# A change to a kernel

A Trainium2 kernel in raw Bass. Each change is traced through the code before it is run; then its result is given, and at the end why.

## The inputs

The reference program's inputs, by name, type and shape:

~~~text
x: float32 [16, 256, 256]
ctx_1024: float32 [16, 256, 256]
L0_xattn_gamma_media: float32 [256]
L0_xattn_beta_media: float32 [256]
L0_xattn_gamma_lat: float32 [256]
L0_xattn_beta_lat: float32 [256]
L0_xattn_Wq: float32 [256, 1024]
L0_xattn_bq: float32 [1024]
L0_xattn_Wkv: float32 [256, 2048]
L0_xattn_bkv: float32 [2048]
L0_xattn_Wo: float32 [1024, 256]
L0_xattn_bo: float32 [256]
L0_ffn_W1: float32 [1024, 256]
L0_ffn_b1: float32 [1024]
L0_ffn_W2: float32 [256, 1024]
L0_ffn_b2: float32 [256]
L0_ffn_scale: float32 []
L1_xattn_Wq_w: float32 [256, 256]
L1_xattn_Wq_b: float32 [256]
L1_xattn_Wk_w: float32 [256, 256]
L1_xattn_Wk_b: float32 [256]
L1_xattn_Wv_w: float32 [256, 256]
L1_xattn_Wv_b: float32 [256]
L1_ffn_Wg: float32 [8, 256, 256]
L1_ffn_Wu: float32 [8, 256, 256]
L1_ffn_Wd: float32 [8, 256, 256]
L1_ffn_Wr: float32 [256, 8]
L1_ffn_temperature: float32 [1]
~~~

## The kernel

This version passes the check below. Parts that the changes do not touch are left out, as marked.

~~~python
import concourse.bass as bass
from concourse import mybir
from contextlib import ExitStack
from dataclasses import dataclass
from typing import Any, Callable
F32 = mybir.dt.float32
F32R = mybir.dt.float32r
ACT = mybir.ActivationFunctionType
ALU = mybir.AluOpType
AX = mybir.AxisListType
P = 128
B = 16
S = 256
D = 256
# ... lines 15 to 17 left out
def f32(ap):
    return ap.bitcast(F32)
class Region:
    def __init__(self, nc, start, size):
        self.nc, self.start, self.top, self.end = nc, start, start, start + size
    def over(self):
        return Region(self.nc, self.start, self.end - self.start)
    def put(self, name, shape, dt=F32, raw=False, odd=None):
        size = 4
        for n in shape[1:]:
            size *= n
        if odd is not None:
            self.top = (self.top - 64 * odd + 127) // 128 * 128 + 64 * odd
        assert self.top + size <= self.end, (name, self.top + size - self.end)
        t = self.nc.alloc_sbuf_tensor_at(name, shape, dt, offset=self.top)
        r = self.nc.alloc_sbuf_tensor_at(name + "_raw", shape, F32, offset=self.top) if raw else None
        self.top += (size + 31) // 32 * 32
# ... lines 35 to 44 stand in the diff
            start += size
@dataclass
class Beside:
    early: Callable
# ... lines 49 to 63 left out
class Order:
    def __init__(self, names, first, before=None, step=0, turn=None):
        self.names, self.first, self.before = names, first, before
        self.step, self.turn = step, turn
# ... lines 68 to 71 left out
    def done(self, name, i):
        if name in self.names[:i]:
            return self.at(len(self.names[:i]) - 1 - self.names[:i][::-1].index(name)) + 1
        back = self.before.index_from_end(name)
        return self.at(-back) + 1
    def index_from_end(self, name):
        return self.names[::-1].index(name) + 1
def latent_attention(nc, ctx, mem, x, ctx_in, x1, g_media, b_media, g_lat, b_lat, Wq, bq, Wkv, bkv, Wo, bo):
    H = 8
    DH = Wq.shape[1] // H
    INNER = H * DH
    KT = 2 * ST
    SK = KT * P
    QSCALE = float(DH) ** -0.5
    RING = 4
    HALF = INNER // 2
    def slot(h, prev, nxt):
# ... lines 89 to 99 left out
        return out + [("T", h, 0), ("T", h, 1)]
    def last_slot(h):
# ... lines 102 to 110 left out
        return out + [("T", h, 0), ("T", h, 1)]
# ... lines 112 to 123 left out
    last = Order(turn_fills(True, False) + [("O", H - 1)], tail_first, Order(loop_names, 0))
    def sem(name):
        return ctx.enter_context(nc.semaphore("a_" + name))
    of = mem.of
    low = of["small"]
# ... lines 129 to 163 left out
    PARTS = ("V0", "K0", "Q0", "V1", "K1", "Q1", "O0", "O1")
    w_in = {part: sem(f"w_in_{part}") for part in PARTS}
    affine_in, c_small, bo_in = sem("affine_in"), sem("c_small"), sem("bo_in")
    consts = sem("consts")
    w_hi, w_lo, bq_ready = sem("w_hi"), sem("w_lo"), sem("bq_ready")
    ring_full, ring_hi, ring_lo = sem("ring_full"), sem("ring_hi"), sem("ring_lo")
    in_x, in_c, in_res = sem("in_x"), sem("in_c"), sem("in_res")
    dve_step, pool_step, took = sem("dve_step"), sem("pool_step"), sem("took")
    var_ready, rstd_ready = sem("var_ready"), sem("rstd_ready")
    ln_ready, lnT_ready, aff_ready, kv_ready = sem("ln_ready"), sem("lnT_ready"), sem("aff_ready"), sem("kv_ready")
    kv_hi = sem("kv_hi")
    sim_full, max_ready, exp_done, inv_ready, prob_ready = (
        sem(n) for n in ("sim_full", "max_ready", "exp_done", "inv_ready", "prob_ready"))
    wo_full, res_ready, x1_ready, x1_out = sem("wo_full"), sem("res_ready"), sem("x1_ready"), sem("x1_out")
# ... lines 178 to 197 left out
    def sync(sp, other):
        def load(part):
# ... lines 200 to 205 left out
            sp.dma_start(weight_part(part)[0], w).then_inc(w_in[part], 16)
# ... lines 207 to 240 left out
    def gpsimd(pool, other):
        def take(s, value):
            pool.wait_ge(s, value)
            pool.sem_inc(took, 1)
# ... lines 245 to 247 left out
        nc.gpsimd.affine_select(out=ident[:], in_=ident[:], compare_op=ALU.not_equal, fill=1.0, base=0,
                                pattern=[[-1, P]], channel_multiplier=1).then_inc(consts, 1)
# ... lines 250 to 260 left out
        def bias_residual(b, prev):
# ... lines 262 to 264 left out
            nc.gpsimd.tensor_tensor(x_res[:], x_res[:], bo_b[:].unsqueeze(1).to_broadcast([P, ST, D]),
                                    ALU.add).then_inc(res_ready, 1)
# ... lines 267 to 289 left out
    def scalar(act, other):
# ... lines 291 to 297 left out
        def weights_high(part):
            act.wait_ge(w_in[part], 16)
            raw, high, _ = weight_part(part)
            nc.scalar.activation(high, raw, ACT.Copy, scale=QSCALE if part[0] == "Q" else 1.0).then_inc(w_hi, 1)
# ... lines 302 to 308 left out
        nc.scalar.activation(bq_s[:], bq_raw[:], ACT.Copy, scale=QSCALE).then_inc(bq_ready, 1)
        act.wait_ge(bq_ready, 1)
        def high_half(order, i):
# ... lines 312 to 323 left out
            elif name[0] == "V":
                nc.scalar.activation(vh[h // KT][:, h % KT, :], bank[:], ACT.Copy).then_inc(ring_hi, 1)
            elif name[0] == "T":
                nc.scalar.activation(pth[:, :, name[2] * P:(name[2] + 1) * P],
                                     bank[:].rearrange("p (k q) -> p k q", k=KT), ACT.Copy).then_inc(ring_hi, 1)
# ... lines 329 to 372 left out
    def vector(dve, other):
        def take(s, value):
            dve.wait_ge(s, value)
            dve.sem_inc(took, 1)
        def norm_stats(b, k):
            src = (c_in, x_in, x_ln)[k]
# ... lines 379 to 389 left out
        def norm_apply(b, k):
            src, dst = ((c_in, c_ln), (x_in, x_ln), (x_ln, x_ln2))[k]
# ... lines 392 to 421 left out
        def low_half(order, i):
# ... lines 423 to 426 left out
            if name[0] == "K":
                nc.vector.scalar_tensor_tensor(ktl[:, h % 2], bank[:], bkv_s[:, 0, h:h + 1], f32(kth[:, h % 2]),
                                               ALU.add, ALU.subtract).then_inc(ring_lo, 1)
# ... lines 430 to 438 left out
            elif name[0] == "T":
                cols = slice(name[2] * P, (name[2] + 1) * P)
                nc.vector.tensor_tensor(ptl[:, :, cols], bank[:].rearrange("p (k q) -> p k q", k=KT),
                                        f32(pth[:, :, cols]), ALU.subtract).then_inc(ring_lo, 1)
            else:
                nc.vector.scalar_tensor_tensor(otl[:, h], bank[:, 0:S], bkv_s[:, 1, h:h + 1], f32(oth[:, h]),
                                               ALU.add, ALU.subtract).then_inc(ring_lo, 1)
# ... lines 446 to 457 left out
        def residual(b):
# ... lines 459 to 461 left out
            nc.vector.tensor_tensor(x_out[:].rearrange("p t d -> p (t d)"), ps_x[:],
                                    x_res[:].rearrange("p t d -> p (t d)"), ALU.add).then_inc(x1_ready, 1)
# ... lines 464 to 517 left out
    def tensor(pe, other):
# ... lines 519 to 542 left out
        def fill(order, i, b):
# ... lines 544 to 548 left out
            if name[0] == "K":
                cols = slice(h * DH, (h + 1) * DH)
                last = product(bank[:], range(DC), lambda c: wkh[:, c, cols], lambda c: wkl[:, c, cols],
                               lambda c: kvh[:, c, :], lambda c: kvl[:, c, :])
            elif name[0] == "Q":
                for j in range(2):
                    cols = slice((2 * h + j) * DH, (2 * h + j + 1) * DH)
                    last = product(bank[:, j * S:(j + 1) * S], range(DC), lambda c: wqh[:, c, cols],
                                   lambda c: wql[:, c, cols], lambda c: kvh[:, c, S:], lambda c: kvl[:, c, S:])
            elif name[0] == "V":
                rows = slice(h % KT * P, (h % KT + 1) * P)
                cols = slice(h // KT * HALF, (h // KT + 1) * HALF)
                last = product(bank[:], range(DC), lambda c: kvh[:, c, rows], lambda c: kvl[:, c, rows],
                               lambda c: wvh[:, c, cols], lambda c: wvl[:, c, cols])
            elif name[0] == "T":
# ... lines 564 to 568 left out
            else:
                pe.wait_ge(ring_lo, order.done(("T", h, ST - 1), i))
                cols = slice(h % KT * DH, (h % KT + 1) * DH)
                last = product(bank[:, 0:S], range(KT), lambda k: vh[h // KT][:, k, cols],
                               lambda k: vl[h // KT][:, k, cols], lambda k: pth[:, k, :], lambda k: ptl[:, k, :])
            last.then_inc(ring_full, 1)
        def project_out(b, order, i, t):
            if t == 0:
                pe.wait_ge(ring_lo, order.done(("O", H - 1), i))
            q = slice(t * P, (t + 1) * P)
# ... lines 579 to 582 left out
        pe.wait_ge(consts, 1)
# ... lines 584 to 625 left out
    def fill_count(h, name):
        at = sum(len(last_slot(k)) for k in range(h))
        return last.at(at + last.names[at:].index(name)) + 1
    names = ("consts", "kv_ready", "x1_ready", "x1_out", "ring_full", "ring_lo", "sim_full", "exp_done", "wo_full", "took")
    sems = dict(zip(names, (consts, kv_ready, x1_ready, x1_out, ring_full, ring_lo, sim_full, exp_done, wo_full, took)))
    return FirstHalf(sync, gpsimd, scalar, vector, tensor, ident, mhalf, (ring, sim, ps_c, ps_x), sems, fill_count)
# ... lines 632 to 638 stand in the diff
    A4 = D // NL
    GOLDEN_CENTER = 1.0 / 2.718281828459045
    GOLDEN_LOWER = 0.5 - 0.2876820724517809
    GOLDEN_UPPER = 0.5
    QSCALE = float(D) ** -0.5
    BANK = {("H", 0): 0, ("H", 1): 1, ("H", 2): 2, ("H", 3): 3, "Y0": 0, "Y1": 1, "V": 2, "B": 0,
            "Q": 1, "S": 3, "T": 0, "A": 2, "O": 1, "C": 3, "R": 0}
    def sem(name):
        return ctx.enter_context(nc.semaphore("b_" + name))
    of = {name: region if name == "low" else region.over() for name, region in mem.of.items()}
    def put(region, name, shape, dt=F32, raw=False, odd=None):
        return of[region].put("b_" + name, shape, dt, raw, odd)
    w1h, (w1_raw, w1l) = put("low", "w1h", [P, DC, HID], F32R, odd=1), put(
        "low", "w1l", [P, DC, HID], F32R, raw=True, odd=1)
# ... lines 653 to 659 stand in the diff
    row_eps, row_rstd = put("low", "row_eps", [ROWS, 1]), put("low", "row_rstd", [ROWS, 1])
    b2_b, bv_b = put("low", "b2_b", [P, D]), put("low", "bv_b", [P, D])
    b1_s = put("low", "b1_s", [P, HC])
    bqk_raw, bqk = put("low", "bqk_raw", [P, 2, DC]), put("low", "bqk", [P, 2, DC, 2], F32R)
# ... lines 664 to 667 left out
    index = put("low", "index", [P, E])
# ... lines 669 to 672 left out
    x1_s, ln = put("inputs", "x1_s", [P, ST, D]), put("inputs", "ln", [P, ST, D])
    xth, xtl = (put("inputs", n, [P, DC, S], F32R, odd=0) for n in ("xth", "xtl"))
    gel = [put("inputs", "gel", [P, ST * S])[:]]
    pr = put("inputs", "pr", [P, ST, S])
    gel.append(pr[:].rearrange("p t s -> p (t s)"))
    x2_s = put("inputs", "x2_s", [P, ST, D])
    HROW = S + 16
    hh, hl = (put("w_values", n, [P, HC, HROW], F32R, odd=0) for n in ("hh", "hl"))
    Q, V, PT = (slice(n, n + 3, 2) for n in (1, 4, 5))
    mh, (wk_raw, ml) = put("w_queries", "mh", [P, DC, D], F32R, odd=1), put("w_queries", "ml", [P, DC, D], F32R, raw=True,
                                                                        odd=1)
    wvh, (wv_raw, wvl) = put("w_queries", "wvh", [P, DC, D], F32R, odd=1), put(
        "w_queries", "wvl", [P, DC, D], F32R, raw=True, odd=1)
    cth, (wq_raw, ctl) = put("w_queries", "cth", [P, DC, S], F32R, odd=0), put(
        "w_queries", "ctl", [P, DC, S], F32R, raw=True, odd=0)
    once = {"K": (wk_raw, mh, ml), "Q": (wq_raw, cth, ctl), "V": (wv_raw, wvh, wvl)}
    v_b, rt = put("w_queries", "v_b", [P, D]), put("w_queries", "rt", [P, S])
    wr = put("w_queries", "wr", [P, DC, P], F32R)
# ... lines 691 to 704 left out
        raw, low = put(HOME[e], f"wel{e}", [P, 3, DC, D], F32R, raw=True, odd=1)
# ... lines 706 to 711 left out
    OWN = {("H", 0): ps_c, ("H", 1): ps_x, ("H", 2): ps_c, ("H", 3): ps_x, "Y0": ps_c, "Y1": ps_x, "A": ps_c,
           "M": ps_c, "UV": ps_x, "B": ps_x, "V": ps_c, "Q": ps_x, "S": ps_c, "T": ps_x, "O": ps_x}
    def bank(n, name):
        return OWN[name] if isinstance(n, int) and n == 0 and name in OWN else ring[BANK[name]]
    small_in = sem("small_in")
    w1_in, w2_in, wqkv_in = sem("w1_in"), sem("w2_in"), sem("wqkv_in")
    expert_in = [sem(f"expert_in{e}") for e in range(E)]
    warm_hi, warm_lo = sem("warm_hi"), sem("warm_lo")
# ... lines 720 to 727 stand in the diff
    consts = sem("consts")
    def of_each(what, names):
        return {n: sem(f"{what}_{n if isinstance(n, str) else n[0] + str(n[1])}") for n in names}
    full = of_each("full", [n for n in BANK if n not in ("Y0", "Y1")])
    hi = of_each("hi", [n for n in BANK if n not in ("Y0", "Y1", "O")])
    lo = of_each("lo", [n for n in BANK if n not in ("Y0", "Y1")])
    x1_in, x1_biased, x2_ready, x2_biased = (sem(n) for n in ("x1_in", "x1_biased", "x2_ready", "x2_biased"))
    y_full = sem("y_full")
    ct_in, ct_hi, ct_lo = sem("ct_in"), sem("ct_hi"), sem("ct_lo")
    stats_ready, var_ready, rstd_ready, ln_ready, veps_ready = (
        {w: sem(f"{n}_{w}") for w in "ABC"}
        for n in ("stats_ready", "var_ready", "rstd_ready", "ln_ready", "veps_ready"))
    gel_ready, max_ready = sem("gel_ready"), sem("max_ready")
    gate_full, up_full, silu_done, he_ready, he_hi, he_lo, down_full, acc_ready = (
        sem(n) for n in ("gate_full", "up_full", "silu_done", "he_ready", "he_hi", "he_lo", "down_full", "acc_ready"))
    sig_ready, dist_ready, exps_ready, wts_ready = (
        sem(n) for n in ("sig_ready", "dist_ready", "exps_ready", "wts_ready"))
    route_step = sem("route_step")
    took = first.sems["took"]
    out_done = sem("out_done")
# ... lines 748 to 756 left out
    def w2_rows(tile):
        return tile[:, 0:W2ROW * HC].rearrange("p (c z) -> p c z", z=W2ROW)[:, :, 0:D]
    def w_piece(w, q, tile):
# ... lines 760 to 762 left out
        return w2_rows(tile).rearrange("p (m two) d -> p two m d", two=2)[:, a, :, b * 2 * A4:(b + 1) * 2 * A4]
    W = {"1": (w1_raw, w1h, w1l), "2": (w2_raw, w2h, w2l)}
    def rank_one(w, q, k):
        a, b = divmod(q, 2)
# ... lines 767 to 773 stand in the diff
    WARM_AT = {2: 0, 3: 1, 4: 2, 5: 2, 6: 3, 7: 4}
    def warm_in(slot):
        return [e for e, s in WARM_AT.items() if s == slot]
    x1_t = x1.rearrange("b (t p) d -> b p t d", p=P)
    out_t = out.rearrange("b (t p) d -> b p t d", p=P)
    x1_r = x1.rearrange("b (g r) d -> b g r d", r=ROWS)[:, 0]
    z_t, z_two = z, z.rearrange("b (r two) d -> b two r d", two=2)
    ct_t = ctxT.rearrange("b (c p) s -> b p c s", p=P)
    def sync(sp):
        def take(s, value):
            sp.wait_ge(s, value)
            sp.sem_inc(took, 1)
        def rows_load(n):
# ... lines 787 to 794 stand in the diff
            for c in range(DC):
                sp.dma_start(odd_raw[:, c, :], z_two[n, 1][:, c * P:(c + 1) * P].rearrange("r p -> p r"),
                             allow_slow_non_contiguous=True).then_inc(spread_in, 16)
# ... lines 798 to 800 left out
        def early(h):
            for dst, src in ((b1_s[:], b1), (bqk_raw[:, 0, :], bq), (bqk_raw[:, 1, :], bk)):
                sp.dma_start(dst, src).then_inc(small_in, 16)
            for dst, src in ((b2_b, b2), (bv_b, bv)):
                sp.dma_start(dst[:], src.to_broadcast([P, D])).then_inc(small_in, 16)
            sp.dma_start(lscale[:], scale.to_broadcast([P, 1])).then_inc(small_in, 16)
# ... lines 807 to 813 left out
        def beside(h, done):
# ... lines 815 to 819 left out
            if done == "input":
                take(lo["H", 2], 1)
# ... lines 822 to 825 left out
                take(x2_ready, 1)
# ... lines 827 to 832 left out
                sp.wait_ge(first.sems["ring_full"], first.fill_count(7, ("T", 7, 1)))
# ... lines 834 to 841 left out
        def rest():
            sp.sem_inc(out_done, 16)
            def turn(t, chain, more, more2, warm):
                if more2:
                    rows_load(t + 2)
                if more:
                    take(ct_lo, t + 1)
                    sp.dma_start(ct_raw[:], ct_t[t + 1]).then_inc(ct_in, 16)
                    take(x2_ready, t + 1)
                    sp.dma_start(x1_s[:], x1_t[t + 1]).then_inc(x1_in, 16)
                if more2:
                    rows_spread(t + 2)
                take(acc_ready, t * E + 2)
# ... lines 855 to 858 left out
    def gpsimd(pool):
        def take(s, value):
            pool.wait_ge(s, value)
            pool.sem_inc(took, 1)
        def rstd_of(n, w):
            take(var_ready[w], n + 1)
            nc.gpsimd.tensor_scalar(veps[:], mv[:, :, 1], EPS, 1.0, ALU.add, ALU.mult).then_inc(veps_ready[w], 1)
            pool.wait_ge(veps_ready[w], n + 1)
            nc.gpsimd.tensor_tensor(rstd[:], veps[:], mhalf[:], ALU.pow).then_inc(rstd_ready[w], 1)
        def bias_x1(n):
            pool.wait_ge(ln_ready["A"], n + 1)
            nc.gpsimd.tensor_tensor(x1_s[:], x1_s[:], b2_b[:].unsqueeze(1).to_broadcast([P, ST, D]), ALU.add)\
                .then_inc(x1_biased, 1)
        def bias_x2(n):
            pool.wait_ge(ln_ready["B"], n + 1)
            nc.gpsimd.tensor_tensor(x2_s[:], x2_s[:], bv_b[:].unsqueeze(1).to_broadcast([P, ST, D]),
                                    ALU.add).then_inc(x2_biased, 1)
# ... lines 876 to 879 left out
        def rows_rstd(n):
            take(row_step, n * 2 + 2)
            nc.gpsimd.tensor_scalar(row_eps[:], row_mv[:, 1:2], EPS, 1.0, ALU.add, ALU.mult).then_inc(row_rstd_step, 1)
            pool.wait_ge(row_rstd_step, n * 2 + 1)
            nc.gpsimd.tensor_tensor(row_rstd[:], row_eps[:], mhalf[0:ROWS, 0:1], ALU.pow).then_inc(row_rstd_step, 1)
        def odd_scaled(n):
            take(spread_in, n * 48 + 48)
            nc.gpsimd.tensor_scalar(odd[:], odd_raw[:], lscale, 1.0, ALU.mult, ALU.mult).then_inc(odd_ready, 1)
            take(odd_ready, n + 1)
        def update(n, w, q):
            if n > 0:
                take(full["H", 3] if w == "1" else y_full, n if w == "1" else n * ST)
            for k in range(2):
                part, row, by = rank_one(w, q, k)
                last = nc.gpsimd.tensor_scalar(part, row, by, 1.0, ALU.mult, ALU.mult)
            last.then_inc(w_made[w], 1)
# ... lines 896 to 907 stand in the diff
            nc.gpsimd.tensor_tensor(low, raw, f32(high), ALU.subtract).then_inc(w_lo[w], 1)
        def expert_low(e):
            for j in range(3):
                pool.wait_ge(warm_hi, 3 * e + 3)
                pool.wait_ge(warm_lo, 3 * e + j)
                raw, dh, dl = expert_piece(e, j)
                nc.gpsimd.tensor_tensor(dl, raw, f32(dh), ALU.subtract).then_inc(warm_lo, 1)
# ... lines 915 to 921 stand in the diff
        def ahead(h):
            if h == 1:
                rows_rstd(0)
            if h == 3:
                odd_scaled(0)
                update(0, "1", 0)
                update(0, "1", 1)
            if h == 4:
                update(0, "1", 2)
                update(0, "1", 3)
                weights_added(0, "1")
            if h == 5:
                rows_rstd(1)
                update(0, "2", 0)
                update(0, "2", 1)
            if h == 6:
                update(0, "2", 2)
                update(0, "2", 3)
                weights_added(0, "2")
            if h == 7:
                weight_low(0, "1", 0)
                weight_low(0, "1", 1)
        def beside(h, done):
            if (h, done) == (0, "begin"):
                rstd_of(0, "A")
            if (h, done) == (0, "probs"):
                weight_low(0, "1", 2)
                weight_low(0, "1", 3)
                bias_x1(0)
            if (h, done) == (1, "probs"):
                for q in range(4):
                    weight_low(0, "2", q)
            if (h, done) == (2, "probs"):
                odd_scaled(1)
            if (h, done) == (3, "probs"):
                pool.wait_ge(first.sems["ring_full"], first.fill_count(2, ("Q", 3)))
                nc.gpsimd.memset(f32(wr[:]), 0.0).then_inc(consts, 1)
                pool.wait_ge(w_ready, 4)
                pool.wait_ge(consts, 2)
                nc.gpsimd.tensor_copy(wr[:, :, 0:2 * E].rearrange("p c (z e) -> p c z e", z=2), f32(wr_two[:]))\
                    .then_inc(consts, 1)
                pool.wait_ge(full["H", 3], 1)
                nc.gpsimd.tensor_copy(bk_wide, f32(bqk[:, 1]).unsqueeze(3).to_broadcast([P, DC, 2, P]))\
                    .then_inc(consts, 1)
                update(1, "1", 0)
                update(1, "1", 1)
            if (h, done) == (4, "begin"):
                rstd_of(0, "B")
            if (h, done) == (4, "probs"):
# ... lines 971 to 974 left out
                update(1, "1", 2)
                update(1, "1", 3)
                weights_added(1, "1")
                update(1, "2", 0)
            if (h, done) == (5, "probs"):
                bias_x1(1)
                for q in range(1, 4):
                    update(1, "2", q)
                weights_added(1, "2")
            if (h, done) == (6, "probs"):
                rows_rstd(2)
            if (h, done) == (7, "probs"):
                rstd_of(0, "C")
                for q in range(4):
                    weight_low(1, "1", q)
        def rest():
            def turn(t, chain, more, more2, warm):
                if more:
                    odd_scaled(t + 1)
# ... lines 994 to 1015 stand in the diff
        def update(n, w, q):
            act.wait_ge(odd_ready, n + 1)
            if w == "1":
                act.wait_ge(full["H", 3], n)
            else:
                act.wait_ge(y_full, n * ST)
            for k in range(2):
                part, row, by = rank_one(w, q, k)
# ... lines 1024 to 1032 stand in the diff
            nc.scalar.activation(high[:], raw[:], ACT.Copy).then_inc(wqkv_hi, 1)
        def folded_high():
            act.wait_ge(m_full, 2)
            nc.scalar.activation(mh[:], halves(OWN["M"]), ACT.Copy, scale=QSCALE).then_inc(wqkv_hi, 1)
# ... lines 1037 to 1042 left out
        def expert_high(e, j):
            act.wait_ge(expert_in[e], 3 * 16)
            raw, high, _ = expert_piece(e, j)
            nc.scalar.activation(high, raw, ACT.Copy).then_inc(warm_hi, 1)
        def context_high(t):
            act.wait_ge(ct_in, t * 16 + 16)
            raw = gel[0].rearrange("p (c s) -> p c s", c=DC) if isinstance(t, int) and t == 0 else ct_raw[:]
            nc.scalar.activation(cth[:], raw, ACT.Copy).then_inc(ct_hi, 1)
# ... lines 1051 to 1053 left out
        def hidden_high(i, e):
            act.wait_ge(he_ready, i * E + e + 1)
            nc.scalar.activation(heh[:, e % 2].rearrange("p c s -> p (c s)"), act_e[:, e % 2, :], ACT.Copy)\
                .then_inc(he_hi, 1)
        def gelu_high(t, n):
# ... lines 1059 to 1066 left out
            act.wait_ge(gel_ready, t * (HC // 2) + n + 1)
            nc.scalar.activation(hh[:, 2 * n:2 * n + 2, 0:S], gel[n % 2].rearrange("p (c s) -> p c s", c=2),
                                 ACT.Copy).then_inc(hi["H", n], 1)
        def copy_high(n, name, dst):
            act.wait_ge(full[name], n + 1)
            nc.scalar.activation(dst, halves(bank(n, name)), ACT.Copy).then_inc(hi[name], 1)
# ... lines 1073 to 1089 left out
        def r_copy(t):
            act.wait_ge(full["R"], 2 * t + 1)
            nc.scalar.activation(rt[:], ring[BANK["R"]][:, 0:S], ACT.Copy).then_inc(hi["R"], 1)
        def tanh_high(t):
            act.wait_ge(lo["R"], t + 1)
            nc.scalar.activation(sig[:], dist[:], ACT.Tanh, scale=thalf[:, 0:1]).then_inc(hi["R"], 1)
        def routing_exps(t):
            act.wait_ge(dist_ready, t + 1)
            nc.scalar.activation(wz[:], dist[:], ACT.Exp, scale=-1.0 / 0.1).then_inc(exps_ready, 1)
            nc.scalar.activation(fb[:], dist[:], ACT.Exp, scale=-1.0 / 0.3).then_inc(exps_ready, 1)
        def early(h):
            if h == 7:
                act.wait_ge(small_in, 16 * 8)
# ... lines 1103 to 1108 stand in the diff
        def beside(h, done):
            if (h, done) == (0, ("V", 5)):
                act.wait_ge(w_ready, 4)
                copy_high(0, "A", xth[:])
                for q in range(4):
                    weight_high(0, "2", q)
# ... lines 1115 to 1118 left out
            if (h, done) == (1, ("T", 1, 1)):
# ... lines 1120 to 1124 left out
            if (h, done) == (3, ("T", 3, 1)):
# ... lines 1126 to 1132 left out
            if (h, done) == (4, ("T", 4, 1)):
# ... lines 1134 to 1138 left out
            if (h, done) == (5, ("T", 5, 1)):
                softmax_exps(0)
            if (h, done) == (6, ("O", 5)):
                copy_high(0, "T", hh[:, PT, 0:S])
# ... lines 1143 to 1148 stand in the diff
                for j in range(3):
                    expert_high(0, j)
            if (h, done) == (8, ("O", 7)):
                for q in range(4):
                    weight_high(1, "2", q)
# ... lines 1154 to 1160 left out
        def rest():
            def turn(t, chain, more, more2, warm):
                i = t - 1
                def experts(slot):
                    for e in warm_in(slot) if warm else ():
# ... lines 1166 to 1177 left out
                experts(1)
                silu(i, 2)
                if chain:
                    context_high(t)
# ... lines 1182 to 1200 stand in the diff
                    row_shift_sums(t)
# ... lines 1202 to 1236 stand in the diff
                    weight_high(t + 1, "2", 2)
                    weight_high(t + 1, "2", 3)
                if chain:
                    tanh_high(t)
            sections_of(act, turn)
        return Beside(early, ahead, beside, rest)
    def vector(dve):
        def take(s, value):
            dve.wait_ge(s, value)
            dve.sem_inc(took, 1)
        def norm_stats(n, w, src):
            for k in range(ST):
                last = nc.vector.bn_stats(stats[:, k, :], src[:, k, :])
            last.then_inc(stats_ready[w], 1)
            take(stats_ready[w], n + 1)
# ... lines 1252 to 1254 left out
        def norm_apply(n, w, src):
            dve.wait_ge(rstd_ready[w], n + 1)
            for k in range(ST):
                last = nc.vector.tensor_scalar(ln[:, k, :], src[:, k, :], mv[:, k, 0:1], rstd[:, k:k + 1],
                                               ALU.subtract, ALU.mult)
            last.then_inc(ln_ready[w], 1)
        def rows_stats(n):
            dve.wait_ge(rows_in, n * 16 + 16)
            nc.vector.bn_stats(row_stats[:], first_rows[:]).then_inc(row_step, 1)
            take(row_step, n * 2 + 1)
            nc.vector.bn_aggr(row_mv[:], row_stats[:]).then_inc(row_step, 1)
        def rows_apply(n):
            dve.wait_ge(row_rstd_step, n * 2 + 2)
            nc.vector.tensor_scalar(first_rows[:], first_rows[:], row_mv[:, 0:1], row_rstd[:], ALU.subtract, ALU.mult)\
                .then_inc(rows_ready, 1)
        def weight_low(n, w, q):
            dve.wait_ge(w_hi[w], n * 4 + q + 1)
            raw, high, low = (w_piece(w, q, tile) for tile in W[w])
            nc.vector.tensor_tensor(low, raw, f32(high), ALU.subtract).then_inc(w_lo[w], 1)
# ... lines 1274 to 1277 left out
        def folded_biases():
            dve.wait_ge(m_full, 1)
            nc.vector.tensor_scalar(v_b[:], OWN["UV"][:, 0:D], QSCALE, None, ALU.mult)
            nc.vector.tensor_reduce(sums[:], OWN["UV"][:, D:D + 6].rearrange("p (n z) -> p n z", z=2), AX.X, ALU.add)\
# ... lines 1282 to 1289 left out
        def expert_low(e, j):
            dve.wait_ge(warm_hi, 3 * e + j + 1)
            if e > 1:
                dve.wait_ge(warm_lo, 3 * e + j)
            raw, dh, dl = expert_piece(e, j)
            nc.vector.tensor_tensor(dl, raw, f32(dh), ALU.subtract).then_inc(warm_lo, 1)
# ... lines 1296 to 1308 left out
        def weigh(i, e):
# ... lines 1310 to 1315 left out
            for k in range(ST):
                last = nc.vector.scalar_tensor_tensor(acc[:, k, :], ps_d[e % 2][:, k * D:(k + 1) * D],
                                                      wts[:, k, e:e + 1], (x2_s if e == 0 else acc)[:, k, :],
                                                      ALU.mult, ALU.add)
# ... lines 1320 to 1345 left out
            nc.vector.tensor_reduce(nmax[:], halves(bank(t, "S")), AX.X, ALU.max, negate=True)\
# ... lines 1347 to 1372 left out
        def distances(t):
            dve.wait_ge(hi["R"], 2 * t + 2)
            nc.vector.tensor_scalar(sig[:], sig[:], 0.5, 0.5, ALU.mult, ALU.add).then_inc(sig_ready, 1)
# ... lines 1376 to 1442 left out
        def beside(h, done):
# ... lines 1444 to 1455 left out
            if (h, done) == (1, ("T", 1, 1)):
# ... lines 1457 to 1461 left out
            if (h, done) == (3, ("T", 3, 1)):
# ... lines 1463 to 1476 left out
            if (h, done) == (4, ("T", 4, 1)):
# ... lines 1478 to 1482 left out
            if (h, done) == (5, ("T", 5, 1)):
# ... lines 1484 to 1487 left out
            if (h, done) == (6, ("O", 5)):
                copy_low(0, "T", hl[:, PT, 0:S], hh[:, PT, 0:S])
            if (h, done) == (6, ("T", 6, 1)):
                copy_low(1, "A", xtl[:], xth[:])
                rows_apply(2)
            if (h, done) == (7, ("T", 7, 1)):
                third_residual(0)
                norm_stats(0, "C", x2_s)
                for j in range(2):
                    expert_low(0, j)
            if (h, done) == (8, ("O", 7)):
                norm_apply(0, "C", x2_s)
                expert_low(0, 2)
            if (h, done) == (8, "residual"):
                copy_low(0, "C", xcl[:], xch[:])
                for j in range(3):
                    expert_low(1, j)
# ... lines 1505 to 1508 left out
                for q in range(4):
                    weight_low(1, "2", q)
        def rest():
            def turn(t, chain, more, more2, warm):
# ... lines 1513 to 1521 stand in the diff
                        gelu_low(t, n)
                    if n + 1 < 4:
                        routing(i, n + 1)
# ... lines 1525 to 1527 left out
                    context_low(t)
                hidden_low(i, 2)
                if chain:
# ... lines 1531 to 1539 stand in the diff
                hidden_low(i, 3)
                if chain:
                    copy_low(t, "V", hl[:, V, 0:S], hh[:, V, 0:S])
# ... lines 1543 to 1551 stand in the diff
                hidden(i, 4)
                hidden_low(i, 4)
                if chain:
                    queries_low(t)
                weigh(i, 3)
                if more2:
                    rows_stats(t + 2)
                if more:
# ... lines 1560 to 1563 left out
                if warm:
                    for j in range(3):
                        expert_low(6, j)
# ... lines 1567 to 1571 left out
                if chain:
                    copy_low(t, "T", hl[:, PT, 0:S], hh[:, PT, 0:S])
                if warm:
                    for j in range(3):
                        expert_low(7, j)
                hidden(i, 6)
# ... lines 1578 to 1583 stand in the diff
                weigh(i, 5)
# ... lines 1585 to 1604 stand in the diff
    def tensor(pe):
        def product(out, parts, left_h, left_l, right_h, right_l):
            for n, part in enumerate(parts):
                lh, ll, rh, rl = left_h(part), left_l(part), right_h(part), right_l(part)
# ... lines 1609 to 1619 left out
        def h_fill(t, n):
            cd = halves(bank(t, ("H", n)))
            for k in range(2):
                cols = slice((2 * n + k) * P, (2 * n + k + 1) * P)
                last = product(cd[:, k, :], range(DC), lambda c: w1h[:, c, cols], lambda c: w1l[:, c, cols],
                               lambda c: xth[:, c, :], lambda c: xtl[:, c, :])
            last.then_inc(full["H", n], 1)
        def y_fill(t, k):
            q = slice(k * P, (k + 1) * P)
            product(bank(t, f"Y{k}")[:, 0:D], range(HC), lambda c: hh[:, c, q], lambda c: hl[:, c, q],
                    lambda c: w2_rows(w2h)[:, c, :], lambda c: w2_rows(w2l)[:, c, :]).then_inc(y_full, 1)
        def fold():
# ... lines 1632 to 1642 left out
            for k in range(DC):
                cols = slice(k * P, (k + 1) * P)
                last = product(cd[:, k, :], range(DC), lambda c: cth[:, c, cols], lambda c: ctl[:, c, cols],
                               lambda c: mh[:, c, :], lambda c: ml[:, c, :])
            last.then_inc(m_full, 1)
        def q_fill(t):
            cd = halves(bank(t, "Q"))
            for k in range(DC):
                cols = slice(k * P, (k + 1) * P)
                last = product(cd[:, k, :], range(DC), lambda c: mh[:, c, cols], lambda c: ml[:, c, cols],
                               lambda c: xth[:, c, :], lambda c: xtl[:, c, :])
            last.then_inc(full["Q"], 1)
        def v_fill(t):
            cd = halves(bank(t, "V"))
            for k in range(ST):
                q = slice(k * P, (k + 1) * P)
# ... lines 1659 to 1661 left out
        def s_fill(t):
            cd = halves(bank(t, "S"))
            for k in range(ST):
                q = slice(k * P, (k + 1) * P)
# ... lines 1666 to 1668 left out
        def t_fill(t):
            pe.wait_ge(hi["S"], t + 1)
            cd = halves(bank(t, "T"))
# ... lines 1672 to 1674 left out
            last.then_inc(full["T"], 1)
        def o_fill(t):
            pe.wait_ge(lo["T"], t + 1)
            cd = halves(bank(t, "O"))
            for k in range(ST):
                q = slice(k * P, (k + 1) * P)
# ... lines 1681 to 1695 left out
        def into(ps, w, e):
            for k in range(2):
                cols = slice(k * P, (k + 1) * P)
# ... lines 1699 to 1722 left out
        def beside(h, done):
# ... lines 1724 to 1745 left out
            if (h, done) == (4, ("K", 6)):
                pe.wait_ge(x2_ready, 1)
                pe.wait_ge(wqkv_lo, 3)
                pe.wait_ge(consts, 4)
# ... lines 1750 to 1783 left out
        def rest():
            pe.wait_ge(first.sems["x1_ready"], B)
            def turn(t, chain, more, more2, warm):
# ... lines 1787 to 1843 left out
                if more:
# ... lines 1845 to 1893 left out
def kernel(x, ctx_1024, L0_xattn_gamma_media, L0_xattn_beta_media, L0_xattn_gamma_lat, L0_xattn_beta_lat, L0_xattn_Wq,
           L0_xattn_bq, L0_xattn_Wkv, L0_xattn_bkv, L0_xattn_Wo, L0_xattn_bo, L0_ffn_W1, L0_ffn_b1, L0_ffn_W2,
           L0_ffn_b2, L0_ffn_scale, L1_xattn_Wq_w, L1_xattn_Wq_b, L1_xattn_Wk_w, L1_xattn_Wk_b, L1_xattn_Wv_w,
           L1_xattn_Wv_b, L1_ffn_Wg, L1_ffn_Wu, L1_ffn_Wd, L1_ffn_Wr, L1_ffn_temperature):
    import numpy as np
    import concourse.bacc as bacc
    from concourse.bass_utils import run_bass_kernel_spmd
    def arr(a):
        return np.asarray(a)
    def cols(a):
# ... lines 1904 to 1920 stand in the diff
        arrays["in_" + name] = a
        aps[name] = nc.dram_tensor("in_" + name, a.shape, mybir.dt.from_np(a.dtype), kind="ExternalInput").ap()
    out = nc.dram_tensor("out_x", (B, S, D), F32, kind="ExternalOutput").ap()
# ... lines 1924 to 1928 left out
~~~

## The check

Each version is built for the chip and then run in the instruction-level simulator with its race detector on. The run must end, and the outputs must be finite and agree with the reference within bounds. A version can fail by a data race, a semaphore race, a deadlock, NaN or inf, wrong values, a read of memory that it has not written, or a refusal by the build. The simulator fills memory that was never written with NaN and refuses most reads of bytes that still belong to an earlier tile.

## Change 1, to the kernel above

~~~diff
--- before.py
+++ after.py
@@ -35,10 +35,10 @@
         return (r, t) if raw else t
 KB = 1024
 class Memory:
-    SIZES = (("low", 50688 - 1024), ("small", 1664), ("inputs", 14 * KB), ("w_values", 17 * KB), ("w_queries", 16 * KB + 128),
+    SIZES = (("low", 50688), ("small", 1664), ("inputs", 14 * KB), ("w_values", 17 * KB), ("w_queries", 16 * KB + 128),
              ("values0", 16 * KB + 128), ("w_keys", 24 * KB + 128), ("scores", 24 * KB + 128),
              ("values1", 48 * KB + 128), ("probs", 8 * KB), ("rows", 4 * KB))
-    def __init__(self, nc, start=2176):
+    def __init__(self, nc, start=1152):
         self.of = {}
         for name, size in self.SIZES:
             self.of[name] = Region(nc, start, size)
@@ -632,7 +632,7 @@
 W2ROW = D + 16
 def ffn_attention_experts(nc, ctx, mem, first, x1, z, ctxT, out, W1T, b1, W2T, b2, scale, Wq, bq, Wk, bk, WvT, bv, Wg, Wu,
                           Wd, Wr, temp):
-    HID = W1T.shape[1]
+    HID = W1T.shape[2]
     HC = HID // P
     E = Wg.shape[0]
     NL = 4
@@ -653,7 +653,7 @@
     w2h, (w2_raw, w2l) = put("low", "w2h", [P, W2ROW * HC], F32R, odd=1), put(
         "low", "w2l", [P, W2ROW * HC], F32R, raw=True, odd=1)
     ROWS = 32
-    first_rows = put("low", "first_rows", [ROWS, D])
+    first_rows, turned_rows = put("low", "first_rows", [ROWS, D]), put("low", "turned_rows", [ROWS, D])
     even_b, odd_raw, odd = put("low", "even_b", [P, 2 * NL, D]), put("low", "odd_raw", [P, DC, 2 * NL]), put(
         "low", "odd", [P, DC, 2 * NL])
     row_stats, row_mv = put("low", "row_stats", [ROWS, 6]), put("low", "row_mv", [ROWS, 2])
@@ -720,8 +720,8 @@
     w_misc, w_ready = sem("w_misc"), sem("w_ready")
     w_in = {"1": w1_in, "2": w2_in}
     w_made, w_hi, w_lo = ({w: sem(f"{n}_{w}") for w in "12"} for n in ("w_made", "w_hi", "w_lo"))
-    rows_in, row_step, row_rstd_step, rows_ready, rows_out, spread_in, odd_ready = (sem(n) for n in (
-        "rows_in", "row_step", "row_rstd_step", "rows_ready", "rows_out", "spread_in", "odd_ready"))
+    rows_in, row_step, row_rstd_step, rows_ready, rows_turned, rows_out, spread_in, odd_ready = (sem(n) for n in (
+        "rows_in", "row_step", "row_rstd_step", "rows_ready", "rows_turned", "rows_out", "spread_in", "odd_ready"))
     wqkv_hi, wqkv_lo = sem("wqkv_hi"), sem("wqkv_lo")
     m_full, uv_step = sem("m_full"), sem("uv_step")
     shift_in, shift_ready = sem("shift_in"), sem("shift_ready")
@@ -767,7 +767,7 @@
         i, piece = 2 * b + k, w_piece(w, q, W[w][0])
         if w == "1":
             return piece[:, k * D:(k + 1) * D], even_b[:, i, :], odd[:, a, i:i + 1]
-        return (piece[:, :, k * A4:(k + 1) * A4], even_b[:, NL + i, :].rearrange("p (a m) -> p m a", m=NL),
+        return (piece[:, :, k * A4:(k + 1) * A4], even_b[:, NL + i, :].rearrange("p (m a) -> p m a", m=NL),
                 odd[:, a, NL + i:NL + i + 1])
     def expert_piece(e, j):
         return [w[e][:, j].rearrange("p c d -> p (c d)") for w in (we_raw, weh, wel)]
@@ -787,8 +787,11 @@
             sp.dma_start(first_rows[:], x1_r[n]).then_inc(rows_in, 16)
         def rows_spread(n):
             take(rows_ready, n + 1)
-            sp.dma_start(z_t[n], first_rows[1:1 + 4 * NL, :]).then_inc(rows_out, 16)
-            take(rows_out, n * 16 + 16)
+            sp.dma_start(z_t[n, 0:2 * NL], first_rows[1:1 + 2 * NL, :]).then_inc(rows_out, 16)
+            sp.dma_start(z_two[n, 1, NL:2 * NL], first_rows[2 + 2 * NL:2 + 4 * NL:2, :]).then_inc(rows_out, 16)
+            take(rows_turned, n + 1)
+            sp.dma_start(z_two[n, 0, NL:2 * NL], turned_rows[1 + 2 * NL:1 + 4 * NL:2, :]).then_inc(rows_out, 16)
+            take(rows_out, n * 48 + 48)
             if not (isinstance(n, int) and n == 0):
                 take(w_made["2"], n * 4)
             sp.dma_start(even_b[:], z_two[n, 0].unsqueeze(0).to_broadcast([P, 2 * NL, D])).then_inc(spread_in, 16)
@@ -896,12 +899,10 @@
         def weights_added(n, w):
             take(w_made[w], n * 4 + 4)
             if w == "1":
-                dst, src = w1_raw[:], W1T.rearrange("(c p) n -> p c n", p=P)
+                dst, src = w1_raw[:].rearrange("p c n -> p (c n)"), W1T.rearrange("p c n -> p (c n)")
             else:
-                dst, src = w2_rows(w2_raw), W2T.rearrange("(c p) d -> p c d", p=P)
-            half = dst.shape[1] // 2
-            for c in (slice(0, half), slice(half, 2 * half)):
-                pool.dma_start(dst[:, c], src[:, c], accum_op=ALU.add).then_inc(w_in[w], 16)
+                dst, src = w2_raw[:], W2T.rearrange("p c d -> p (c d)")
+            pool.dma_start(dst, src, accum_op=ALU.add, max_dma_last_dim=HC * W2ROW * 2).then_inc(w_in[w], 16)
         def weight_low(n, w, q):
             take(w_hi[w], n * 4 + q + 1)
             raw, high, low = (w_piece(w, q, tile) for tile in W[w])
@@ -915,7 +916,9 @@
         def early(h):
             if h == 4:
                 for e in range(E):
-                    last = nc.gpsimd.memset(index[:, e:e + 1], float(e))
+                    nc.gpsimd.memset(index[:, e:e + 1], float(e))
+                for c in range(HC):
+                    last = nc.gpsimd.memset(f32(w2_raw[:, c * W2ROW + D:(c + 1) * W2ROW]), 0.0)
                 last.then_inc(consts, 1)
                 pool.wait_ge(consts, 1)
                 pool.wait_ge(small_in, 16 * 8)
@@ -994,22 +997,24 @@
                 if warm:
                     expert_low(2)
                     expert_low(3)
+                    expert_low(4)
                 if chain:
                     rstd_of(t, "B")
+                if more:
+                    weights_added(t + 1, "1")
+                if chain:
                     row_shifts(t)
                     bias_x2(t)
-                if more:
-                    weights_added(t + 1, "1")
+                if warm:
+                    expert_low(5)
+                if more:
                     rstd_of(t + 1, "A")
+                    weights_added(t + 1, "2")
                     bias_x1(t + 1)
                     if more2:
                         rows_rstd(t + 2)
-                    weights_added(t + 1, "2")
                 if chain:
                     rstd_of(t, "C")
-                if more:
-                    for q in range(4):
-                        weight_low(t + 1, "1", q)
             sections_of(pool, turn)
         return Beside(early, ahead, beside, rest)
     def scalar(act):
@@ -1024,9 +1029,13 @@
                 last = nc.scalar.activation(part, row, ACT.Copy, scale=by)
             last.then_inc(w_made[w], 1)
         def weight_high(n, w, q):
-            act.wait_ge(w_in[w], n * 32 + 32)
+            act.wait_ge(w_in[w], n * 16 + 16)
             raw, high, _ = (w_piece(w, q, tile) for tile in W[w])
             nc.scalar.activation(high, raw, ACT.Copy).then_inc(w_hi[w], 1)
+        def rows_in_order(n):
+            act.wait_ge(rows_ready, n + 1)
+            nc.scalar.activation(turned_rows[:].rearrange("r (m a) -> r m a", m=NL),
+                                 first_rows[:].rearrange("r (a m) -> r m a", m=NL), ACT.Copy).then_inc(rows_turned, 1)
         def attention_weight_high(name):
             act.wait_ge(wqkv_in, 3 * 16)
             raw, high, _ = once[name]
@@ -1103,6 +1112,10 @@
                 nc.scalar.activation(bqk[:, :, :, 0], bqk_raw[:], ACT.Copy).then_inc(w_misc, 1)
                 nc.scalar.activation(wr_two[:, :, 0, :], wr_raw[:], ACT.Copy).then_inc(w_misc, 1)
         def ahead(h):
+            if h == 3:
+                rows_in_order(0)
+            if h == 7:
+                rows_in_order(1)
             if h >= 6:
                 weight_high(0, "1", 2 * h - 12)
                 weight_high(0, "1", 2 * h - 11)
@@ -1143,6 +1156,7 @@
             if (h, done) == (6, ("T", 6, 1)):
                 copy_high(1, "A", xth[:])
             if (h, done) == (7, ("O", 6)):
+                rows_in_order(2)
                 for q in range(4):
                     weight_high(1, "1", q)
             if (h, done) == (7, ("T", 7, 1)):
@@ -1182,19 +1196,19 @@
                 hidden_high(i, 2)
                 experts(2)
                 if more:
-                    update(t + 1, "1", 0)
-                    update(t + 1, "1", 1)
+                    for q in range(4):
+                        update(t + 1, "1", q)
                 silu(i, 3)
                 hidden_high(i, 3)
                 if chain:
                     copy_high(t, "V", hh[:, V, 0:S])
                 experts(3)
                 if more:
-                    update(t + 1, "1", 2)
+                    update(t + 1, "2", 0)
                 if chain:
                     copy_high(t, "B", xth[:])
                 if more:
-                    update(t + 1, "1", 3)
+                    update(t + 1, "2", 1)
                 silu(i, 4)
                 hidden_high(i, 4)
                 if chain:
@@ -1202,35 +1216,36 @@
                     queries_high(t)
                 experts(4)
                 if more:
-                    update(t + 1, "2", 0)
-                    update(t + 1, "2", 1)
+                    update(t + 1, "2", 2)
+                    update(t + 1, "2", 3)
                 silu(i, 5)
                 if chain:
                     softmax_exps(t)
                 hidden_high(i, 5)
                 if more:
-                    update(t + 1, "2", 2)
-                    update(t + 1, "2", 3)
+                    weight_high(t + 1, "1", 0)
+                    weight_high(t + 1, "1", 1)
                 if chain:
                     copy_high(t, "T", hh[:, PT, 0:S])
                 silu(i, 6)
                 hidden_high(i, 6)
                 if more:
                     copy_high(t + 1, "A", xth[:])
-                    weight_high(t + 1, "1", 0)
-                    weight_high(t + 1, "1", 1)
+                    weight_high(t + 1, "1", 2)
+                    weight_high(t + 1, "1", 3)
                 silu(i, 7)
                 hidden_high(i, 7)
                 if more:
-                    weight_high(t + 1, "1", 2)
+                    weight_high(t + 1, "2", 0)
                 if chain:
                     c_high(t)
                 if more:
-                    weight_high(t + 1, "1", 3)
-                    weight_high(t + 1, "2", 0)
                     weight_high(t + 1, "2", 1)
                 if chain:
                     r_copy(t)
+                if more2:
+                    rows_in_order(t + 2)
+                if chain:
                     silu(t, 0)
                     hidden_high(t, 0)
                 if more:
@@ -1513,9 +1528,10 @@
                 i = t - 1
                 hidden(i, 1)
                 routing(i, 0)
+                if chain and not warm:
+                    weight_low(t, "2", 2)
                 hidden_low(i, 1)
                 if chain and not warm:
-                    weight_low(t, "2", 2)
                     weight_low(t, "2", 3)
                 for n in range(HC // 2):
                     if chain:
@@ -1531,9 +1547,6 @@
                     second_residual(t)
                     norm_stats(t, "B", x2_s)
                 weigh(i, 1)
-                if warm:
-                    for j in range(3):
-                        expert_low(4, j)
                 if chain:
                     norm_apply(t, "B", x2_s)
                 hidden(i, 3)
@@ -1543,9 +1556,6 @@
                 weigh(i, 2)
                 if chain:
                     copy_low(t, "B", xtl[:], xth[:])
-                if warm:
-                    for j in range(3):
-                        expert_low(5, j)
                 if more:
                     dve.wait_ge(x1_in, t * 16 + 32)
                     norm_stats(t + 1, "A", x1_s)
@@ -1578,6 +1588,8 @@
                 if chain:
                     third_residual(t)
                     norm_stats(t, "C", x2_s)
+                if more:
+                    weight_low(t + 1, "1", 0)
                 hidden_low(i, 6)
                 if more:
                     copy_low(t + 1, "A", xtl[:], xth[:])
@@ -1585,20 +1597,28 @@
                 if chain:
                     norm_apply(t, "C", x2_s)
                 hidden(i, 7)
+                if more:
+                    weight_low(t + 1, "1", 1)
                 hidden_low(i, 7)
+                if more:
+                    weight_low(t + 1, "1", 2)
                 if chain:
                     copy_low(t, "C", xcl[:], xch[:])
                 if more2:
                     rows_apply(t + 2)
                 weigh(i, 6)
                 weigh(i, 7)
+                if more:
+                    weight_low(t + 1, "1", 3)
                 if chain:
                     hidden(t, 0)
                     scores_sum(t)
+                if more:
+                    weight_low(t + 1, "2", 0)
+                if chain:
                     hidden_low(t, 0)
                     distances(t)
                 if more:
-                    weight_low(t + 1, "2", 0)
                     weight_low(t + 1, "2", 1)
             sections_of(dve, turn)
         return Beside(early, ahead, beside, rest)
@@ -1904,17 +1924,20 @@
         return arr(a).reshape(-1, P).T
     def row(a):
         return arr(a).reshape(1, -1)
+    def padded(a):
+        chunks = arr(a).reshape(-1, P, a.shape[1]).transpose(1, 0, 2)
+        return np.pad(chunks, ((0, 0), (0, 0), (0, W2ROW - a.shape[1])))
     group_a = dict(
         g_media=cols(L0_xattn_gamma_media), b_media=cols(L0_xattn_beta_media), g_lat=cols(L0_xattn_gamma_lat),
         b_lat=cols(L0_xattn_beta_lat), Wq=arr(L0_xattn_Wq), bq=cols(L0_xattn_bq), Wkv=arr(L0_xattn_Wkv),
         bkv=arr(L0_xattn_bkv).reshape(2, -1, P).transpose(2, 0, 1), Wo=arr(L0_xattn_Wo), bo=row(L0_xattn_bo))
     group_b = dict(
-        W1T=arr(L0_ffn_W1).T, b1=cols(L0_ffn_b1), W2T=arr(L0_ffn_W2).T, b2=row(L0_ffn_b2), scale=row(L0_ffn_scale),
+        W1T=arr(L0_ffn_W1).T.reshape(-1, P, L0_ffn_W1.shape[0]).transpose(1, 0, 2), b1=cols(L0_ffn_b1), W2T=padded(arr(L0_ffn_W2).T), b2=row(L0_ffn_b2), scale=row(L0_ffn_scale),
         Wq1=arr(L1_xattn_Wq_w), bq1=cols(L1_xattn_Wq_b), Wk1=arr(L1_xattn_Wk_w), bk1=cols(L1_xattn_Wk_b),
         WvT=arr(L1_xattn_Wv_w).T, bv1=row(L1_xattn_Wv_b), Wg=arr(L1_ffn_Wg), Wu=arr(L1_ffn_Wu), Wd=arr(L1_ffn_Wd),
         Wr=arr(L1_ffn_Wr), temp=row(L1_ffn_temperature))
     tokens = dict(x=arr(x), ctx_in=arr(ctx_1024), ctxT=arr(ctx_1024).transpose(0, 2, 1))
-    nc = bacc.Bacc("TRN2", target_bir_lowering=False, num_devices=1, dynamic_dma_scratch_size=2048)
+    nc = bacc.Bacc("TRN2", target_bir_lowering=False, num_devices=1, dynamic_dma_scratch_size=1024)
     arrays, aps = {}, {}
     for name, a in {**tokens, **group_a, **group_b}.items():
         a = np.ascontiguousarray(a)
~~~

### Trace

1. Hunks in order.
 - Memory: "low" goes 49664 to 50688 and `start` 2176 to 1152.
 - `HID` is read from `W1T.shape[2]`.
 - `turned_rows` [32, 256] joins "low"; semaphore `rows_turned` is new.
 - `rank_one` reads `even_b` rows NL+i as "(m a)" instead of "(a m)".
 - `rows_spread` issues three stores, and `rows_out` counts 48 per n.
 - `weights_added` issues one accumulate DMA over flat rows.
 - `early(4)` clears the pad of `w2_raw`.
 - Pool `rest`: gains `expert_low(4)` and `expert_low(5)`, loses `weight_low "1"`, and `weights_added` moves.
 - Scalar: `w_in` counts 16 per n; `rows_in_order` is new; updates and `weight_high` move earlier.
 - Vector: gains `weight_low "1"` and loses experts 4 and 5.
 - Host: `W1T` and `W2T` layouts change; scratch goes 2048 to 1024.

2. Space. The old "low" ended at 2176 + 49664 = 51840; the new one ends at 1152 + 50688 = 51840, so every later region keeps its address. `turned_rows` takes 256 * 4 = 1024 bytes, the same as the growth, and 1024 is a multiple of 128, so `odd` padding after it is unchanged. Both starts are multiples of 128. The old start was scratch 2048 + 128 and the new one is 1024 + 128. "low" is not opened by `over()`, so nothing of the first half aliases it.

3. Host shapes. W1.T is (256, 1024); reshape gives (2, 128, 1024) and transpose (128, 2, 1024), so `shape[2]` is 1024 and HC is 8. `padded` turns (1024, 256) into (128, 8, 256) and pads to (128, 8, 272), flat 2176. `w2_raw` is [P, 272 * 8] = 2176. `w1_raw` flat is 2 * 1024 = 2048, equal to the source. Partition p of chunk c is row c * 128 + p, as the old "(c p) n -> p c n" had it.

4. Row mapping of z. z row j is `first_rows[1 + j]`, j from 0 to 15. `z_t[n, 0:8]` takes rows 1 to 8. `z_two[n, 1, 4:8]` is z rows 9, 11, 13, 15, and `first_rows[10:18:2]` is rows 10, 12, 14, 16: correct. `z_two[n, 0, 4:8]` is z rows 8, 10, 12, 14, and `turned_rows[9:17:2]` is rows 9, 11, 13, 15: correct. All sixteen rows are written once. The step over partitions is in dim 0, where the Trainium skill's DMA page takes the partition from.

5. Permutation. `rows_in_order` writes turned[m * 64 + a] = first[a * 4 + m]. The old view of `even_b` gave element (m, a) from a * 4 + m; the new view reads m * 64 + a of the turned row. The values agree, and the shape [P, 4, 64] matches `piece[:, :, k * A4:(k + 1) * A4]`. The odd rows, which become per-partition factors, stay unturned, as before. Rows NL+i of `even_b`, i in 0..3, are exactly `z_two[n, 0, 4:8]`.

6. Could `first_rows` be reloaded while ScalarE still reads it? `rows_load(n+1)` follows `rows_spread(n)` on SP, and the latter has `take(rows_turned, n + 1)`, raised by the ScalarE copy itself. Could `turned_rows` be overwritten while a store reads it? `rows_in_order(n+1)` waits `rows_ready` n+2, which needs `rows_apply(n+1)`, then `rows_in`, then the load issued after `take(rows_out, n * 48 + 48)`. For n = 0 that is 48, all three stores; for n = 15 it is 768. An intermediate count is never waited on, so the shared semaphore is sound.

7. Pad bytes. The accumulate now reads the 16 pad columns of each `w2_raw` chunk; who writes them first? `nc.gpsimd.memset(f32(w2_raw[:, c * W2ROW + D:(c + 1) * W2ROW]), 0.0)` covers 256..271 of all eight chunks. The last one raises `consts`, and Pool waits on it. The DMA comes in `ahead(6)`, after the updates and `take(w_made[w], n * 4 + 4)`. The source pad is 0, so it stays 0 at each later n. `w2_rows` cuts the pad out for every other reader.

8. Accumulate DMA. It is issued from Pool, as the Trainium skill requires for accumulation. One DMA raises `w_in` by 16, and `weight_high` waits 16 * (n + 1). At 4 bytes an element a w2 row is 8704 bytes, and `max_dma_last_dim` is 8 * 272 * 2 = 4352; that reads as bytes and gives two pieces of 1088 elements. The unit of that argument is not printed. About 256 data pairs per DMA are fewer than the 512 of an old w2 half, so a halved ring is plausible.

9. Update order. `update(t+1, "1", q)` waits `full["H", 3]` at t+1, so PE has finished with `w1l`, which shares bytes with `w1_raw`. `update(t+1, "2", 0)` now stands before `copy_high(t, "B")`; it waits `y_full` (t+1) * 2. B depends on the second residual, which needs Y of t, so the wait asks nothing that the next line did not already need. Pool's `weights_added "1"` now precedes `row_shifts(t)`; it needs ScalarE only up to the line before `silu(i, 3)`, while `row_shift_sums` is later on ScalarE. No cycle appears.

10. Experts. Pool's `expert_low(4)` waits `warm_hi` 15, raised in `experts(2)` on ScalarE after `hidden_high(i, 2)`. It stands before `rstd_of(t, "B")`; DVE needs that only at `norm_apply(t, "B")`, where the old code already waited on expert 4 just before. `expert_low(5)` sits after `bias_x2`, whose `ln_ready["B"]` comes earlier on DVE. `warm_lo` runs 0..5 on DVE, 6..17 on Pool, then DVE's `expert_low(6, j)` waits 18 + j: one ordered chain.

11. `weight_low "1"` on DVE, one middle trip. Piece 0 needs `weight_high(t+1, "1", 0)`, after `hidden_high(i, 5)`; DVE reaches it after `copy_low(t, "T")`. Pieces 1 to 3 need ScalarE's lines before `silu(i, 7)`; piece "2", 0 needs the one before `c_high`. Each is upstream of data that DVE awaits nearby. `w_lo["1"]` still rises 4 per turn, and its change from Pool to DVE is ordered through the H fills and updates.

12. `rows_in_order(t + 2)` on ScalarE after `r_copy(t)` waits on `rows_apply(t + 2)`. DVE reaches that after `copy_low(t, "C")`, fed by the earlier `c_high(t)`; its `row_rstd_step` comes from Pool after `bias_x1(t + 1)`. Nothing there needs a later ScalarE line. In the last trips `more2` guards load, stats, apply, turn and spread alike. For rows 0 to 2, SP's and DVE's `ahead` lines are partly left out; `rows_apply(2)` at (6, T) does precede ScalarE's (7, O6).

13. Weighing. No printed line shows an unordered access, a wrong count or a bad shape. The riskiest new access is the accumulate over the pad, closed by the `memset` with `consts`; the next is the reuse of `first_rows`, closed by `take(rows_turned, n + 1)`. What remains is the descriptor argument with the smaller scratch, and left-out SP placements. The forecast is a pass.

Verdict before the run: it passes the check (chance of passing: 75 in 100).

### Result

The version passed the check.

## Why change 1 passed

A near version failed with a data race:

~~~text
RaceCondition: Single-core race (core 0)
READ(b_xth_132) without proper synchronization with prior op WRITE(b_xth_132) which is Pool instruction #423, but this READ is only synchronized with Pool instructions through #422.
Prior Instruction I-917 :  PL TensorCopy wait:S[b_full_H3]>=1 out=[dt.float32r@b_xth_132_set:[[512, 128], [1, 512]]] in=[dt.float32@b_bqk_120_set+4:[[8, 128], [1, 4], [0, 128]]]  update:S[b_consts]++1
[cut]
~~~

From that version to this one:

~~~diff
--- before.py
+++ after.py
@@ -917,10 +917,9 @@
             if h == 4:
                 for e in range(E):
-                    last = nc.gpsimd.memset(index[:, e:e + 1], float(e))
-                last.then_inc(consts, 1)
+                    nc.gpsimd.memset(index[:, e:e + 1], float(e))
                 for c in range(HC):
                     last = nc.gpsimd.memset(f32(w2_raw[:, c * W2ROW + D:(c + 1) * W2ROW]), 0.0)
                 last.then_inc(consts, 1)
-                pool.wait_ge(consts, 2)
+                pool.wait_ge(consts, 1)
                 pool.wait_ge(small_in, 16 * 8)
         def ahead(h):
@@ -962,5 +961,5 @@
                 nc.gpsimd.memset(f32(wr[:]), 0.0).then_inc(consts, 1)
                 pool.wait_ge(w_ready, 4)
-                pool.wait_ge(consts, 3)
+                pool.wait_ge(consts, 2)
                 nc.gpsimd.tensor_copy(wr[:, :, 0:2 * E].rearrange("p c (z e) -> p c z e", z=2), f32(wr_two[:]))\
                     .then_inc(consts, 1)
@@ -1247,4 +1246,5 @@
                 if more2:
                     rows_in_order(t + 2)
+                if chain:
                     silu(t, 0)
                     hidden_high(t, 0)
~~~

The delicate place is the count on `consts` in the second half. Pool raises it after the index and pad memsets, after `nc.gpsimd.memset(f32(wr[:]), 0.0)`, after the copy into `wr`, and after the copy into `bk_wide`. In this version those four increments give 1, 2, 3, 4, since only the last pad memset carries `last.then_inc(consts, 1)`. TensorE's unchanged `pe.wait_ge(consts, 4)` therefore covers the `bk_wide` copy.

The near version raised `consts` once for the index and again for the pad. Pool's own waits were renumbered to 2 and 3, but the printed TensorE wait is 4 in the passing kernel and no hunk touches it. The `bk_wide` copy then makes 5, and 4 is reached one copy early.

The message fits: the prior write is Pool #423, a TensorCopy from `b_bqk` into bytes of `b_xth` that raises `b_consts`, while the read is ordered only through #422. The reader is not named; it is likely a TensorE read behind that wait. The rule comes from the code and the message: a `wait_ge` on a counted semaphore covers only the increments that reach its number.

On a chip. No chip run of this version is shown, and a pass in the simulator leaves that open.

The trace in hindsight. The forecast was right. Step 7 came nearest: it says the last memset "raises `consts`, and Pool waits on it", which is true. It stops at that Pool wait and never carries the count through 2 and 3 to `pe.wait_ge(consts, 4)`, so the real risk stayed open. Step 13 names the accumulate over the pad as the riskiest access and this memset with `consts` as what closes it, but for the pad bytes only. Recounted and sound: 51840, 2176, 8704, 256 against 512, 48 and 768, and the `warm_lo` chain to 18. Step 8 guessed the unit of `max_dma_last_dim` and the ring's capacity; the pass settles only that the build and simulator accept the argument and the smaller scratch, not what the unit is. Step 12 rested partly on left-out `ahead` lines, whose order also passed.

To carry over. When a change puts new work under an existing counted semaphore, recount every later increment in order and check each absolute wait on it, on every engine, not only the producer's own next wait.
